# A change to a kernel

A Trainium2 kernel in Tile. Each change is traced through the code before it is run; then its result is given, and at the end why.

## The inputs

From the reference program:

~~~python
kernel_name = 'mk_conv_attn_hybrid_d2_conv_nchw128_04632b'
def setup_inputs(seed: int = 0):
    np.random.seed(seed)
    _w = jnp.asarray
    def _rec_inputs():
        import jax
        import jax.numpy as jnp
        _gk = jax.random.key(seed)
        x = -0.0005207 + 1.001 * jax.random.normal(jax.random.fold_in(_gk, 1), (4, 128, 64, 64), jnp.float32)
        return x
    x = _rec_inputs()
    def _L0_conv_setup():
        import jax, jax.numpy as jnp
        import numpy as np
        B, C, H, W = (4, 128, 64, 64)
        MEDIA_C = 64
        key = jax.random.key(seed)
        ks = jax.random.split(key, 5)
        return {'x': jax.random.normal(ks[0], (B, C, H, W), dtype=jnp.float32), 'wq': jax.random.normal(ks[1], (MEDIA_C, C), dtype=jnp.float32) * (1.0 / np.sqrt(C)), 'wk': jax.random.normal(ks[2], (MEDIA_C, C), dtype=jnp.float32) * (1.0 / np.sqrt(C)), 'wv': jax.random.normal(ks[3], (MEDIA_C, C), dtype=jnp.float32) * (1.0 / np.sqrt(C)), 'wo': jax.random.normal(ks[4], (C, MEDIA_C), dtype=jnp.float32) * (1.0 / np.sqrt(MEDIA_C))}
    _L0_conv_all = _L0_conv_setup()
    _L0_conv_in = {k: v for k, v in _L0_conv_all.items() if k in ('wq', 'wk', 'wv', 'wo', )}
    del _L0_conv_all
    def _L1_attn_setup():
        import jax, jax.numpy as jnp
        import numpy as np
        B, T, C = (4, 4096, 128)
        key = jax.random.key(seed)
        k1, k2, k3, k4 = jax.random.split(key, 4)
        x = jax.random.normal(k1, (B, T, C), dtype=jnp.float32)
        Wq = jax.random.normal(k2, (C, C), dtype=jnp.float32) * C ** (-0.5)
        Wk = jax.random.normal(k3, (C, C), dtype=jnp.float32) * C ** (-0.5)
        Wv = jax.random.normal(k4, (C, C), dtype=jnp.float32) * C ** (-0.5)
        return {'x': x, 'Wq': Wq, 'Wk': Wk, 'Wv': Wv}
    _L1_attn_all = _L1_attn_setup()
    _L1_attn_in = {k: v for k, v in _L1_attn_all.items() if k in ('Wq', 'Wk', 'Wv', )}
    del _L1_attn_all
    def _L1_ffn_setup():
        import jax, jax.numpy as jnp
        import numpy as np
        BN_EPS = 1e-05
        key = jax.random.key(seed)
        k1, k2, k3 = jax.random.split(key, 3)
        B, T, I, H = (64, 2048, 128, 128)
        x = jax.random.normal(k1, (B, T, I), dtype=jnp.float32)
        W = jax.random.normal(k2, (H, I), dtype=jnp.float32) * (1.0 / np.sqrt(I))
        V = jnp.linalg.qr(jax.random.normal(k3, (H, H), dtype=jnp.float32))[0]
        gamma = jnp.ones((H,), dtype=jnp.float32)
        beta = jnp.zeros((H,), dtype=jnp.float32)
        return {'x': x, 'W': W, 'V': V, 'gamma': gamma, 'beta': beta}
    _L1_ffn_all = _L1_ffn_setup()
    _L1_ffn_in = {k: v for k, v in _L1_ffn_all.items() if k in ('W', 'V', 'gamma', 'beta', )}
    del _L1_ffn_all
    return {
        "x": x,
        "L0_conv_wq": _L0_conv_in["wq"],
        "L0_conv_wk": _L0_conv_in["wk"],
        "L0_conv_wv": _L0_conv_in["wv"],
        "L0_conv_wo": _L0_conv_in["wo"],
        "L1_attn_Wq": _L1_attn_in["Wq"],
        "L1_attn_Wk": _L1_attn_in["Wk"],
        "L1_attn_Wv": _L1_attn_in["Wv"],
        "L1_ffn_W": _L1_ffn_in["W"],
        "L1_ffn_V": _L1_ffn_in["V"],
        "L1_ffn_gamma": _L1_ffn_in["gamma"],
        "L1_ffn_beta": _L1_ffn_in["beta"],
    }
~~~

## The kernel

This version passes the check below. Parts that the changes do not touch are left out, as marked.

~~~python
from contextlib import ExitStack
import concourse.bass as bass
import concourse.tile as tile
from concourse import mybir
from concourse.bass import ds, ts
from concourse.masks import make_causal_mask, make_identity
from concourse._compat import with_exitstack
F32 = mybir.dt.float32
AF = mybir.ActivationFunctionType
ALU = mybir.AluOpType
AX = mybir.AxisListType
PSUM = bass.MemoryType.PSUM
P = 128
BLK = 512
CHUNK = 1024
LN_EPS = 1e-5
BN_EPS = 1e-5
@with_exitstack
def general_path(
    ctx: ExitStack,
    tc: tile.TileContext,
    x: bass.AP,
# ... lines 23 to 34 left out
):
    nc = tc.nc
    B, C, N = x.shape
    M = c_wqT.shape[1]
    assert C == P and M == P // 2 and N % CHUNK == 0
    NT = N // P
    NB = N // BLK
    TPB = BLK // P
    const = ctx.enter_context(tc.tile_pool(name="const", bufs=1))
    xpool = ctx.enter_context(tc.tile_pool(name="x", bufs=1))
    xs = xpool.tile([P, B, N], F32, name="xs")
    def load(name, shape, *parts):
        t = const.tile(shape, F32, name=name)
        for dst, src in parts:
            nc.scalar.dma_start(out=dst(t), in_=src)
        return t
# ... lines 51 to 62 left out
    vf = load("vf", [P, P], (whole, f_vT))
    gamma = load("gamma", [P, 1], (whole, f_gamma))
    beta = load("beta", [P, 1], (whole, f_beta))
    ident = const.tile([P, P], F32, name="ident")
    make_identity(nc, ident)
    cmask = const.tile([P, P], F32, name="cmask")
    make_causal_mask(nc, cmask, mask_val=-1e30)
    avg = const.tile([P, P], F32, name="avg")
    nc.gpsimd.memset(avg, 1.0 / C)
    center = const.tile([P, P], F32, name="center")
    nc.vector.tensor_scalar(center, ident, 1.0 / C, None, ALU.subtract)
    def layernorm(b, ps_c, wk, use):
        live = {}
        for s in range(NB + 2):
            if s < NB:
                ps = ps_c.tile([P, 2, BLK], F32, tag="s", name="ln_ps")
                nc.tensor.matmul(ps[:, 0, :], lhsT=center, rhs=xs[:, b, ts(s, BLK)], start=True, stop=True)
                sq = wk.tile([P, BLK], F32, tag="ln_sq", name="ln_sq")
                nc.scalar.activation(sq, ps[:, 0, :], AF.Square)
                live[s] = (ps, sq)
            if 0 <= s - 1 < NB:
                ps, sq = live.pop(s - 1)
                nc.tensor.matmul(ps[:, 1, :], lhsT=avg, rhs=sq, start=True, stop=True)
                var = wk.tile([P, BLK], F32, tag="ln_var", name="ln_var")
                nc.vector.tensor_scalar(var, ps[:, 1, :], LN_EPS, None, ALU.add)
                nc.vector.reciprocal(var, var)
                nc.scalar.activation(var, var, AF.Sqrt)
# ... lines 90 to 94 left out
    with tc.tile_pool(name="qkv", bufs=2) as qkv, tc.tile_pool(name="work", bufs=2) as wk, tc.tile_pool(
        name="prob", bufs=3
    ) as prob, tc.tile_pool(name="probT", bufs=4) as probT, tc.tile_pool(
        name="stat", bufs=8
    ) as stat, tc.tile_pool(name="ps_s", bufs=2, space=PSUM) as ps_s, tc.tile_pool(
        name="ps_t", bufs=2, space=PSUM
    ) as ps_t, tc.tile_pool(name="ps_v", bufs=2, space=PSUM) as ps_v:
        def attention(rows, cols, v, dv, causal, finish):
            halves = dv == M
            items = []
            for i in range(NT):
                keys = (i + 1) * P if causal else N
                nch = -(-keys // CHUNK)
                items += [(i, c, min(CHUNK, keys - c * CHUNK), c == nch - 1) for c in range(nch)]
# ... lines 109 to 112 left out
            for s in range(len(items) + 6):
                if s < len(items):
                    i, c, w, last = items[s]
                    ps = ps_s.tile([P, 2, BLK], F32, tag="s", name="sc")
                    for h in range(-(-w // BLK)):
                        wh = min(BLK, w - h * BLK)
                        part = slice(h * M, h * M + M) if halves else slice(0, P)
                        diag = causal and last and (h + 1) * BLK >= w
                        nc.tensor.matmul(
                            ps[:, h, :wh],
# ... lines 123 to 127 left out
                        if diag:
                            nc.tensor.matmul(ps[:, h, wh - P : wh], lhsT=ident, rhs=cmask, start=False, stop=True)
                    sc = ps.rearrange("p a b -> p (a b)")[:, :w]
                    new = stat.tile([P, 1], F32, tag="neg", name="neg")
                    corr = None
                    if c == 0:
                        nc.vector.tensor_reduce(new, sc, AX.X, ALU.max, negate=True)
                    else:
                        mx = stat.tile([P, 1], F32, tag="mx", name="mx")
                        nc.vector.tensor_reduce(mx, sc, AX.X, ALU.max, negate=True)
                        nc.vector.tensor_tensor(new, mx, neg, ALU.min)
                        corr = stat.tile([P, 1], F32, tag="corr", name="corr")
                        nc.scalar.activation(corr, neg, AF.Exp, bias=new, scale=-1.0)
                    neg = new
                    p = prob.tile([P, CHUNK], F32, tag="p", name="p")
                    nc.scalar.activation(p[:, :w], sc, AF.Exp, bias=new)
                    state[s] = (p, corr)
                if 0 <= s - 2 < len(items):
                    i, c, w, last = items[s - 2]
                    p, corr = state[s - 2]
                    pts = []
                    for h in range(-(-w // BLK)):
                        n = min(TPB, w // P - h * TPB)
                        pt_ps = ps_t.tile([P, TPB, P], F32, tag="t", name="pt_ps")
                        for j in range(n):
                            nc.tensor.transpose(pt_ps[:, j, :], p[:, ts(h * TPB + j, P)], ident)
                        pt = probT.tile([P, TPB, P], F32, tag="pt", name="pt")
                        if h == 0:
                            nc.vector.tensor_copy(pt[:, :n, :], pt_ps[:, :n, :])
                        else:
                            nc.scalar.copy(pt[:, :n, :], pt_ps[:, :n, :])
                        pts += [pt[:, j, :] for j in range(n)]
                    state[s - 2] = (pts, corr)
                if 0 <= s - 3 < len(items):
                    i, c, w, last = items[s - 3]
                    pts, corr = state.pop(s - 3)
                    pv = ps_v.tile([P, BLK], F32, tag="v", name="pv")
# ... lines 165 to 172 left out
                    if c == 0:
                        acc = wk.tile([P, dv + 1], F32, tag="acc", name="acc")
                        nc.vector.tensor_copy(acc, pv[:, : dv + 1])
                    else:
                        nc.vector.scalar_tensor_tensor(
                            acc, in0=acc, scalar=corr, in1=pv[:, : dv + 1], op0=ALU.mult, op1=ALU.add
                        )
                    if last:
                        if i % TPB == 0:
                            grp = wk.tile([P, TPB, dv], F32, tag="grp", name="grp")
                        rec = stat.tile([P, 1], F32, tag="rec", name="rec")
# ... lines 184 to 190 left out
        def conv_layer(b):
            q = qkv.tile([P, N], F32, tag="q", name="q0")
            k = qkv.tile([P, N], F32, tag="k", name="k0")
            v = qkv.tile([P, NT, M + 1], F32, tag="v", name="v0")
            nc.gpsimd.memset(v[:, :, M : M + 1], 1.0)
            for blk in range(NB):
                xb = xs[:, b, ts(blk, BLK)]
                ps = ps_s.tile([P, 2, BLK], F32, tag="s", name="qk_ps")
# ... lines 199 to 202 left out
                vp = ps_t.tile([P, TPB, P], F32, tag="t", name="v_ps")
# ... lines 204 to 206 left out
            def finish(g, o):
                tp = ps_t.tile([P, TPB, P], F32, tag="t", name="oT_ps")
                for j in range(TPB):
                    nc.tensor.transpose(tp[:M, j, :], o[:, j, :], ident)
                oT = wk.tile([M, TPB, P], F32, tag="oT", name="oT")
                nc.scalar.copy(oT, tp[:M])
                op = ps_t.tile([P, BLK], F32, tag="t", name="o_ps")
                nc.tensor.matmul(op, lhsT=wo0, rhs=oT.rearrange("p a b -> p (a b)"), start=True, stop=True)
                xb = xs[:, b, ts(g, BLK)]
                nc.vector.tensor_tensor(xb, op, xb, ALU.add)
            attention(k, q, v, M, False, finish)
        def attn_layer(b):
            q = qkv.tile([P, N], F32, tag="q", name="q1")
            k = qkv.tile([P, N], F32, tag="k", name="k1")
            v = qkv.tile([P, NT, P + 1], F32, tag="v", name="v1")
            nc.gpsimd.memset(v[:, :, P : P + 1], 1.0)
            def project(blk, xhat):
                qp = ps_t.tile([P, BLK], F32, tag="t", name="q_ps")
                nc.tensor.matmul(qp, lhsT=wq1, rhs=xhat, start=True, stop=True)
                nc.scalar.mul(q[:, ts(blk, BLK)], qp, float(P) ** -0.5)
                kp = ps_t.tile([P, BLK], F32, tag="t", name="k_ps")
                nc.tensor.matmul(kp, lhsT=wk1, rhs=xhat, start=True, stop=True)
                nc.vector.tensor_copy(k[:, ts(blk, BLK)], kp)
                vp = ps_t.tile([P, TPB, P], F32, tag="t", name="v_ps")
                for j in range(TPB):
                    nc.tensor.matmul(vp[:, j, :], lhsT=xhat[:, ts(j, P)], rhs=wv1, start=True, stop=True)
                nc.scalar.copy(v[:, ts(blk, TPB), :P], vp)
            layernorm(b, ps_s, wk, project)
            def finish(g, o):
                tp = ps_t.tile([P, TPB, P], F32, tag="t", name="oT_ps")
                for j in range(TPB):
                    nc.tensor.transpose(tp[:, j, :], o[:, j, :], ident)
                xb = xs[:, b, ts(g, BLK)]
                nc.vector.tensor_tensor(xb, tp.rearrange("p a b -> p (a b)"), xb, ALU.add)
            attention(q, k, v, P, True, finish)
        for b in range(B):
# ... lines 243 to 245 left out
    with tc.tile_pool(name="wx", bufs=1) as wxp, tc.tile_pool(name="fwork", bufs=3) as wk:
        wx = wxp.tile([P, N, B], F32, name="wx")
        stats = wxp.tile([P, B * NB, nc.vector.BN_STATS_DIM], F32, name="stats")
        with tc.tile_pool(name="ps_ln", bufs=2, space=PSUM) as ps_ln, tc.tile_pool(
            name="ps_wx", bufs=3, space=PSUM
        ) as ps_wx:
            for b in range(B):
                def project(blk, xhat, b=b):
                    wp = ps_wx.tile([P, BLK], F32, tag="w", name="wx_ps")
                    nc.tensor.matmul(wp, lhsT=wf, rhs=xhat, start=True, stop=True)
                    nc.vector.bn_stats(stats[:, b * NB + blk, :], wp)
                    nc.scalar.copy(wx[:, ts(blk, BLK), b], wp)
                layernorm(b, ps_ln, wk, project)
        mv = wxp.tile([P, nc.vector.BN_AGGR_DIM], F32, name="mv")
        nc.vector.bn_aggr(mv, stats)
        scale = wxp.tile([P, 1], F32, name="scale")
        nc.vector.tensor_scalar(scale, mv[:, 1:2], BN_EPS, None, ALU.add)
        nc.vector.reciprocal(scale, scale)
        nc.scalar.activation(scale, scale, AF.Sqrt)
        nc.vector.tensor_tensor(scale, scale, gamma, ALU.mult)
        shift = wxp.tile([P, 1], F32, name="shift")
        nc.vector.tensor_tensor(shift, mv[:, 0:1], scale, ALU.mult)
        nc.vector.tensor_tensor(shift, beta, shift, ALU.subtract)
        STEPS = BLK // B
        with tc.tile_pool(name="ys", bufs=3) as ysp, tc.tile_pool(
            name="ps_y", bufs=2, space=PSUM
        ) as ps_y, tc.tile_pool(name="ps_o", bufs=2, space=PSUM) as ps_o:
            def preload(kb):
                wn = wk.tile([P, STEPS, B], F32, tag="wn", name="wn")
                nc.vector.tensor_scalar(wn, wx[:, ts(kb, STEPS), :], scale, shift, ALU.mult, ALU.add)
                ps = ps_y.tile([P, STEPS, B], F32, tag="y", name="y_ps")
                nc.tensor.matmul(ps, lhsT=ident, rhs=wn, start=True, stop=False, skip_group_check=True)
                return ps
            nblk = N // STEPS
            prev = None
            nxt = preload(0)
            for kb in range(nblk):
                ps = nxt
                y = ysp.tile([P, STEPS, B], F32, tag="y", name="y")
                for t in range(STEPS):
                    if prev is not None:
                        nc.tensor.matmul(
                            ps[:, t, :], lhsT=vf, rhs=prev, start=False, stop=t == STEPS - 1, skip_group_check=True
                        )
                    nc.scalar.activation(y[:, t, :], ps[:, t, :], AF.Sigmoid)
                    prev = y[:, t, :]
                    if t == STEPS // 2 and kb + 1 < nblk:
                        nxt = preload(kb + 1)
                o = ysp.tile([P, B, STEPS], F32, tag="o", name="o")
                nc.gpsimd.tensor_tensor(o, xs[:, :, ts(kb, STEPS)], y.rearrange("p t b -> p b t"), ALU.add)
                op = ps_o.tile([P, B, P], F32, tag="o", name="oT_ps")
                for b in range(B):
                    nc.tensor.transpose(op[:, b, :], o[:, b, :], ident)
                oT = ysp.tile([P, B, P], F32, tag="oT", name="oT")
                nc.vector.tensor_copy(oT, op)
                nc.sync.dma_start(out=out[:, ts(kb, STEPS), :].rearrange("b n c -> n b c"), in_=oT)
@with_exitstack
def fast_path(
# ... lines 304 to 320 left out
):
    nc = tc.nc
    B, C, N = x.shape
    M = c_wqT.shape[1]
    assert C == P and M == P // 2 and N % CHUNK == 0
    NT = N // P
    NB = N // BLK
    TPB = BLK // P
    SHIFT = 32.0
    LOW, HIGH = 1e-25, 1e25
    WARM, TOL, STEPS = 12, 1e-6, 16
    NCH = N // STEPS
    CPB = BLK // STEPS
    S = nc.vector.STREAM_SQUARE_SIZE
    Q = P // S
    const = ctx.enter_context(tc.tile_pool(name="const", bufs=1))
    xpool = ctx.enter_context(tc.tile_pool(name="x", bufs=1))
    dram = ctx.enter_context(tc.tile_pool(name="dram", bufs=1, space=bass.MemoryType.DRAM))
    dram2 = ctx.enter_context(tc.tile_pool(name="dram2", bufs=2, space=bass.MemoryType.DRAM))
    xs = xpool.tile([P, B, N], F32, name="xs")
    x2 = dram.tile([B, N, P], F32, name="x2")
    def load(engine, name, shape, *parts):
        t = const.tile(shape, F32, name=name)
        for dst, src in parts:
            engine.dma_start(out=dst(t), in_=src)
        return t
# ... lines 347 to 355 left out
    ident = const.tile([P, P], F32, name="ident")
    make_identity(nc, ident)
    ones = const.tile([P, 1], F32, name="ones")
    nc.gpsimd.memset(ones, 1.0)
    nshift = const.tile([P, 1], F32, name="nshift")
    nc.gpsimd.memset(nshift, -SHIFT)
    mhalf = const.tile([P, TPB], F32, name="mhalf")
    nc.gpsimd.memset(mhalf, -0.5)
    minus = const.tile([P, P], F32, name="minus")
    nc.vector.tensor_scalar(minus, ident, -1.0, None, ALU.mult)
    fold = const.tile([P, P], F32, name="fold")
    nc.vector.tensor_reduce(
        fold[:, :S], ident.rearrange("p (q r) -> p r q", r=S), AX.X, ALU.add
    )
    for q in range(1, Q):
        nc.vector.tensor_copy(fold[:, ts(q, S)], fold[:, :S])
    quarter = const.tile([P, TPB, Q], F32, name="quarter")
    for j in range(TPB):
        nc.vector.tensor_reduce(quarter[:, j], ident.rearrange("p (q r) -> p q r", r=S), AX.X, ALU.add)
    wf = const.tile([P, P], F32, name="wf")
    vf = const.tile([P, P], F32, name="vf")
    gamma = const.tile([P, 1], F32, name="gamma")
    beta = const.tile([P, 1], F32, name="beta")
    wo2 = load(nc.gpsimd, "wo2", [P, P], (top, c_woT), (bottom, c_woT))
    wqT = load(nc.gpsimd, "wqT", [P, P], (whole, a_wqT))
    wkT = load(nc.gpsimd, "wkT", [P, P], (whole, a_wkT))
    wv1 = load(nc.gpsimd, "wv1", [P, P], (whole, a_wv))
    good = const.tile([P, 1], F32, name="good")
    g1 = const.tile([P, P], F32, name="g1")
    recs = const.tile([P, 2, B, NT], F32, name="recs")
    stats = const.tile([P, B * NB - 1, nc.vector.BN_STATS_DIM], F32, name="stats")
    ends = const.tile([P, 9], F32, name="ends")
    nc.gpsimd.memset(ends[:, 0:1], float((B * NB - 1) * BLK))
    spare = const.tile([P, 1], F32, name="spare")
    def rsqrt(y, var, z):
        nc.gpsimd.tensor_tensor(y, var, mhalf[:, : y.shape[-1]], ALU.pow)
        nc.vector.tensor_tensor(z, y, y, ALU.mult)
        nc.vector.tensor_tensor(z, z, var, ALU.mult)
        nc.vector.tensor_scalar(z, z, -0.5, 1.5, ALU.mult, ALU.add)
        nc.vector.tensor_tensor(y, y, z, ALU.mult)
    with tc.tile_pool(name="batch", bufs=1) as batch, tc.tile_pool(name="rows", bufs=2) as rowp, tc.tile_pool(
        name="prob", bufs=4
    ) as prob, tc.tile_pool(name="work", bufs=2) as wk, tc.tile_pool(name="stat", bufs=4) as stat, tc.tile_pool(
        name="ps_s", bufs=2, space=PSUM
    ) as ps_s, tc.tile_pool(name="ps_a", bufs=1, space=PSUM) as ps_a, tc.tile_pool(
        name="ps_m", bufs=2, space=PSUM
    ) as ps_m:
        def misc(name):
            return ps_m.tile([P, BLK], F32, tag="m", name=name)
        wp = misc("warm_ps")
        for _ in range(12):
            nc.tensor.matmul(wp[:, :P], lhsT=ident, rhs=ident, start=True, stop=True)
        def form():
            gp = misc("g_ps")
            nc.tensor.matmul(gp[:, :P], lhsT=wqT, rhs=wkT, start=True, stop=True)
            nc.vector.tensor_copy(g1, gp[:, :P])
        def load_rest():
            for t, src in ((wf, f_wT), (vf, f_vT), (gamma, f_gamma), (beta, f_beta)):
                nc.gpsimd.dma_start(out=t, in_=src)
        class Batch:
            pass
# ... lines 417 to 419 left out
        def cols0(b, m):
            bt = bs[b]
            if m == 0:
                bt.kr = batch.tile([P, 2, N // 2], F32, tag="kr", name="kr")
                bt.swap = batch.tile([P, N // 2], F32, tag="swap", name="swap")
                bt.v = batch.tile([P, NT, M], F32, tag="v", name="v0")
            for h, w in enumerate((wqk, wkq)):
                ps = misc("kr_ps")
                nc.tensor.matmul(ps, lhsT=w, rhs=xs[:, b, ts(m + h * NB // 2, BLK)], start=True, stop=True)
                if h:
                    nc.scalar.copy(bt.kr[:, h, ts(m, BLK)], ps)
                else:
                    nc.vector.tensor_copy(bt.kr[:, h, ts(m, BLK)], ps)
                rows, keys = slice(M - h * M, P - h * M), slice(h * M, h * M + M)
                nc.sync.dma_start(out=bt.swap[keys, ts(m, BLK)], in_=bt.kr[rows, h, ts(m, BLK)])
        def vals0(b, m):
            ps = misc("v_ps")
            for h in range(2):
                nc.tensor.matmul(
                    ps[h * M : h * M + M], lhsT=wv0, rhs=xs[:, b, ts(m + h * NB // 2, BLK)], start=True, stop=True
                )
            vT = wk.tile([P, BLK], F32, tag="vT", name="vT")
            nc.scalar.copy(vT, ps)
            return vT
        def vals0_by_tokens(b, m, vT):
            ps = misc("vT_ps")
            for j in range(TPB):
                nc.tensor.transpose(ps[:, ts(j, P)], vT[:, ts(j, P)], ident)
            v = bs[b].v.rearrange("p (h t) c -> p t h c", h=2)[:, ts(m, TPB)]
            nc.scalar.copy(v, ps.rearrange("p (t h c) -> p t h c", h=2, c=M))
        def rows0(b, g):
            h, m = g // (NB // 2), g % (NB // 2)
            bt = bs[b]
            half = [bt.swap, bt.swap]
            half[1 - h] = bt.kr[:, h]
            bt.next.append([half[i][i * M : i * M + M, ts(m, BLK)] for i in range(2)])
        def tokens0(b, g):
            nc.sync.dma_start(
                out=xs[:, b, ts(g, BLK)].rearrange("p (j c) -> p j c", c=P),
                in_=xT[b, ts(g, BLK)].rearrange("(j p) c -> p j c", p=P),
            )
        def rows1(b, g):
            ps = misc("r_ps")
            nc.tensor.matmul(ps, lhsT=g1, rhs=bs[b].xhT[:, ts(g, BLK)], start=True, stop=True)
            r = rowp.tile([P, BLK], F32, tag="r", name="rows1")
            nc.vector.tensor_copy(r, ps)
            bs[b].next.append(r)
        def project(layer, b, g, agg, den):
            dp = misc("den_ps")
            rec = recs[:, layer, b, ts(g, TPB)]
            if layer:
                sq = wk.tile([P, TPB * Q, S], F32, tag="sq", name="sq")
                nc.vector.transpose(out=sq.rearrange("p a b -> p (a b)"), in_=den)
                part = stat.tile([P, TPB * Q], F32, tag="part", name="part")
                nc.vector.tensor_reduce(part, sq, AX.X, ALU.add)
                nc.tensor.matmul(dp[:, : TPB * Q], lhsT=fold, rhs=part, start=True, stop=True)
                own = stat.tile([P, TPB, Q], F32, tag="own", name="own")
                nc.vector.tensor_tensor(
                    own, dp[:, : TPB * Q].rearrange("p (j q) -> p j q", q=Q), quarter, ALU.mult
                )
                nc.vector.tensor_reduce(rec, own, AX.X, ALU.add)
            else:
                for j in range(TPB):
                    nc.tensor.transpose(dp[:, ts(j, P)], den[:, ts(j, P)], ident)
                nc.vector.tensor_reduce(rec, dp.rearrange("p (j k) -> p j k", k=P), AX.X, ALU.add)
            nc.vector.reciprocal(rec, rec)
            op = misc("o_ps")
            for j in range(TPB):
                nc.tensor.matmul(
                    op[:, ts(j, P)], lhsT=agg[:, ts(j, P)], rhs=wv1 if layer else wo2, start=True, stop=True
                )
            for j in range(TPB):
                t = xs[:, b, ds(g * BLK + j * P, P)]
                nc.vector.scalar_tensor_tensor(
                    t, in0=op[:, ts(j, P)], scalar=rec[:, j : j + 1], in1=t, op0=ALU.mult, op1=ALU.add
                )
        def normed(b, g, dst):
            st = stat.tile([P, TPB, nc.vector.BN_STATS_DIM], F32, tag="st", name="ln_st")
            mv = stat.tile([P, TPB, nc.vector.BN_AGGR_DIM], F32, tag="mv", name="ln_mv")
# ... lines 499 to 501 left out
            var = stat.tile([P, TPB], F32, tag="var", name="ln_var")
            nc.vector.tensor_scalar(var, mv[:, :, 1], LN_EPS, None, ALU.add)
            y = stat.tile([P, TPB], F32, tag="rstd", name="ln_rstd")
            rsqrt(y, var, stat.tile([P, TPB], F32, tag="z", name="ln_z"))
# ... lines 506 to 508 left out
                )
        def transposed(src, dst, name, engine):
            ps = misc(name)
            for j in range(TPB):
                nc.tensor.transpose(ps[:, ts(j, P)], src[:, j], ident)
            engine(dst, ps)
        def in_range():
            r = recs.rearrange("p l b t -> p (l b t)")
            r2 = wk.tile([P, BLK], F32, tag="den", name="r2")[:, : 2 * B * NT]
            nc.vector.tensor_scalar(r2, r, LOW, None, ALU.is_ge)
            nc.vector.tensor_scalar(r, r, HIGH, None, ALU.is_le)
            nc.vector.tensor_tensor(r, r, r2, ALU.mult)
            nc.vector.tensor_reduce(good, r, AX.X, ALU.add)
        def ahead():
            mv = stat.tile([P, nc.vector.BN_AGGR_DIM], F32, tag="mv1", name="mv1")
            nc.vector.bn_aggr(mv, stats)
            nc.vector.tensor_copy(ends[:, 1:2], mv[:, 0:1])
            nc.vector.tensor_tensor(ends[:, 2:3], mv[:, 1:2], ends[:, 0:1], ALU.mult)
        def finish0(b, g):
            agg, den = bs[b].agg, bs[b].den
            def norm():
                if g == 0:
                    bs[b].xh = batch.tile([P, NT, P], F32, tag="xh", name="xh")
                    bs[b].xhT = batch.tile([P, N], F32, tag="xhT", name="xhT")
                normed(b, g, bs[b].xh[:, ts(g, TPB)])
            yield 2, lambda: (project(0, b, g, agg, den), norm())
            fill.append(
                lambda: transposed(bs[b].xh[:, ts(g, TPB)], bs[b].xhT[:, ts(g, BLK)], "xhT_ps", nc.scalar.copy)
            )
        def finish1(b, g):
            agg, den = bs[b].agg, bs[b].den
            mem = {}
            final = b == B - 1 and g == NB - 1
            def warm(n, rhs):
                ps = ps_s.tile([P, 2 * BLK], F32, tag="s", name="warm_ps")
                for _ in range(n):
                    nc.tensor.matmul(ps[:, : BLK // 2].rearrange("p (a c) -> p a c", c=P) if len(rhs.shape) == 3 else ps[:, : BLK // 2], lhsT=ident, rhs=rhs, start=True, stop=True)
            def first():
                if final:
                    nc.scalar.activation(spare, agg[:, 0:1], AF.Sigmoid)
                project(1, b, g, agg, den)
                if final:
                    warm(9, agg[:, : BLK // 2])
                nc.sync.dma_start(
                    out=x2[b, ts(g, BLK)].rearrange("(j p) c -> p j c", p=P),
                    in_=xs[:, b, ts(g, BLK)].rearrange("p (j c) -> p j c", c=P),
                )
                mem["xh"] = wk.tile([P, TPB, P], F32, tag="xh2", name="xh2")
                normed(b, g, mem["xh"])
            def second():
                mem["xhT"] = wk.tile([P, BLK], F32, tag="xhT2", name="xhT2")
# ... lines 560 to 563 left out
                sq = wk.tile([P, Q, TPB, S], F32, tag="sqT", name="sqT")
# ... lines 565 to 567 left out
                by_c = dram2.tile([Q, S, Q, P], F32, tag="by_c", name="by_c")
# ... lines 569 to 572 left out
                    )
                nc.sync.dma_start(out=mem["xhT"], in_=by_c.rearrange("c r q k -> (c r) (q k)"))
            def third():
                wp = misc("wx_ps")
                nc.tensor.matmul(wp, lhsT=wf, rhs=mem["xhT"], start=True, stop=True)
                if b == B - 1 and g == NB - 1:
                    in_range()
                nc.vector.bn_stats(ends[:, 3:] if final else stats[:, b * NB + g], wp)
                if b == B - 1 and g == NB - 2:
                    ahead()
                to = xs[:, b, ts(g, BLK)]
                if final:
                    nc.scalar.copy(to.rearrange("p (s c) -> p s c", c=CPB), wp.rearrange("p (c s) -> p s c", s=STEPS))
                    warm(6, to[:, : BLK // 2])
                else:
                    nc.scalar.copy(
                        to.rearrange("p (s j q u) -> p s j q u", q=Q, j=TPB, s=STEPS),
                        wp.rearrange("p (q j u s) -> p s j q u", q=Q, j=TPB, s=STEPS),
                    )
            yield 1, first
            yield 3, second
            yield 1 if final else 4, third
        class Item:
            pass
        items, blocks = [], []
        def block(layer, b, g, pairs):
            blocks.append((layer, b, g))
            for k, tiles in enumerate(pairs):
                it = Item()
                it.layer, it.b, it.g, it.tiles = layer, b, g, tiles
                it.first, it.last = k == 0, k == len(pairs) - 1
                items.append(it)
        for b in range(B):
            for g in range(NB):
                block(0, b, g, [((t, 0, BLK), (t + NT // 2, 0, BLK)) for t in range(NT // 2)])
            for g in range(NB):
                full = [((t, 0, BLK), (t + 1, 0, BLK)) for t in range(0, TPB * g, 2)]
                d = [(TPB * g + r, r * P, BLK - r * P) for r in range(TPB)]
                block(1, b, g, full + [(d[0], d[1]), (d[2], d[3])])
        def scores(it):
            ps = ps_s.tile([P, 2 * BLK], F32, tag="s", name="s_ps")
# ... lines 614 to 616 left out
            for h, (t, q0, n) in enumerate(it.tiles):
                if it.layer == 0:
                    part = slice(h * M, h * M + M)
                    for c in range(2):
                        nc.tensor.matmul(
                            ps[c * M : c * M + M, off : off + n],
                            lhsT=bs[it.b].kr[part, h, ds(t % (NT // 2) * P + c * M, M)],
                            rhs=rows[h],
                            start=True,
                            stop=True,
                        )
                else:
                    lhsT, rhs = bs[it.b].xhT[:, ts(t, P)], rows[:, q0:]
                    nc.tensor.matmul(ps[:, off : off + n], lhsT=lhsT, rhs=rhs, start=True, stop=True)
                it.at.append((t, q0, n, off))
                off += n
            it.p = prob.tile([P, 2 * BLK], F32, tag="p", name="p")
            if it.layer == 0:
                nc.scalar.activation(it.p[:, :off], ps[:, :off], AF.Exp, bias=nshift)
            else:
                nc.scalar.activation(it.p[:, :off], ps[:, :off], AF.Exp, scale=float(P) ** -0.5)
                for t, q0, n, o in it.at:
                    if t >= TPB * it.g:
                        nc.gpsimd.affine_select(
                            out=it.p[:, o : o + P],
                            in_=it.p[:, o : o + P],
# ... lines 643 to 648 left out
        def sums(it):
            if it.first:
                bs[it.b].dsum = wk.tile([P, 2, BLK], F32, tag="dsum", name="dsum")
            it.den = den = bs[it.b].dsum
            if all(n == BLK for _, _, n, _ in it.at):
                flat = den.rearrange("p a b -> p (a b)")
                if it.first:
                    nc.vector.tensor_copy(flat, it.p)
                else:
                    nc.vector.tensor_tensor(flat, flat, it.p, ALU.add)
                return
            for h, (t, q0, n, o) in enumerate(it.at):
                if it.first:
                    if q0:
                        nc.gpsimd.memset(den[:, h, :q0], 0.0)
                    nc.vector.tensor_copy(den[:, h, q0:], it.p[:, o : o + n])
                else:
                    nc.vector.tensor_tensor(den[:, h, q0:], den[:, h, q0:], it.p[:, o : o + n], ALU.add)
        def values(it):
            bt = bs[it.b]
            if it.first:
                bt.acc = ps_a.tile([P, 2, BLK], F32, tag="a", name="acc")
            for h, (t, q0, n, o) in enumerate(it.at):
                if it.layer == 0:
                    for r in range(2):
                        part = slice(r * M, r * M + M)
                        nc.tensor.matmul(
# ... lines 676 to 678 left out
                            start=it.first,
                            stop=it.last,
                        )
                else:
                    nc.tensor.matmul(
                        bt.acc[:, 0, q0:],
                        lhsT=bt.xh[:, t],
                        rhs=it.p[:, o : o + n],
                        start=it.first and h == 0,
                        stop=it.last and h == 1,
                    )
            if it.last:
                bt.agg = wk.tile([P, BLK], F32, tag="agg", name="agg")
                if it.layer == 0:
                    half = wk.tile([P, 2, BLK], F32, tag="half", name="half")
                    nc.scalar.copy(half, bt.acc)
                    nc.vector.tensor_tensor(bt.agg, half[:, 0], half[:, 1], ALU.add)
                else:
                    nc.scalar.copy(bt.agg, bt.acc[:, 0])
                bt.den = wk.tile([P, BLK], F32, tag="den", name="den")
                nc.vector.tensor_tensor(bt.den, it.den[:, 0], it.den[:, 1], ALU.add)
        waiting = []
        fill = []
        def push(slot, chain):
            step = next(chain, None)
            if step:
                waiting.append((slot + step[0], step[1], chain))
        def keys(b, m):
            mem = []
            return [
                lambda: cols0(b, m),
                lambda: mem.append(vals0(b, m)),
                lambda: vals0_by_tokens(b, m, mem[0]),
            ]
        parts = [keys(0, m) for m in range(NB // 2)]
        for task in parts[0][:2] + parts[1][:1] + parts[0][2:]:
            task()
        SKEW = 2
        side = parts[1][1:] + parts[2] + parts[3] + [form]
        def rows():
            if blocks:
                layer, b, g = blocks.pop(0)
                (rows1 if layer else rows0)(b, g)
                if layer == 0:
                    started.append((b, g))
        def tokens():
            while started:
                b, g = started.pop(0)
                tokens0(b, g)
                if g == 2 and b + 1 < B:
                    nc.gpsimd.tensor_copy(
                        xs[:, b + 1].rearrange("p (k n) -> p k n", n=CHUNK)[:, :, 0], bs[b].agg[:, : N // CHUNK]
                    )
                    for k in range(N // CHUNK):
                        nc.sync.dma_start(out=xs[:, b + 1, ts(k, CHUNK)], in_=x[b + 1, :, ts(k, CHUNK)])
# ... lines 734 to 736 left out
        for s in range(len(items) + SKEW + 16):
            if s < len(items):
                it = items[s]
                if it.first:
                    bs[it.b].rows = bs[it.b].next.pop(0)
                    if it.layer and it.g == 1 and it.b + 1 < B:
                        for m in range(NB // 2):
                            side += keys(it.b + 1, m)
                scores(it)
            if 0 <= s - SKEW < len(items):
                it = items[s - SKEW]
                values(it)
                if it.last:
                    rows()
                    tokens()
                    if fill:
                        fill.pop(0)()
                    push(s, (finish1 if it.layer else finish0)(it.b, it.g))
            if s < len(items):
                sums(items[s])
            due = [w for w in waiting if w[0] <= s]
            if due:
# ... lines 759 to 761 left out
                push(s, w[2])
            elif side:
                side.pop(0)()
                if not side and items[s].b == 0 and items[s].layer == 0:
                    tokens()
                    load_rest()
        assert not waiting and not side and not fill
    with tc.tile_pool(name="xr", bufs=1) as xrp, tc.tile_pool(name="y", bufs=2) as yp, tc.tile_pool(
        name="ps_y", bufs=1, space=PSUM
    ) as ps_y, tc.tile_pool(name="ps_r", bufs=4, space=PSUM) as ps_r:
        HALVES = NCH // P
        by_chunk = lambda t: t.rearrange("b (h q s) c -> b h q s c", q=P, s=STEPS)
        xr = xrp.tile([P, B, HALVES, STEPS, P], F32, name="xr")
        for b in range(B):
            for h in range(HALVES):
                nc.sync.dma_start(out=xr[:, b, h], in_=by_chunk(x2)[b, h])
        mv = xrp.tile([P, nc.vector.BN_AGGR_DIM], F32, name="mv")
        nc.vector.bn_aggr(mv, ends)
        scale = xrp.tile([P, 1], F32, name="scale")
        var = xrp.tile([P, 1], F32, name="var")
        nc.vector.tensor_scalar(var, mv[:, 1:2], BN_EPS, None, ALU.add)
        rsqrt(scale, var, xrp.tile([P, 1], F32, name="z"))
        nc.vector.tensor_tensor(scale, scale, gamma, ALU.mult)
        shift = xrp.tile([P, 1], F32, name="shift")
        nc.vector.tensor_tensor(shift, mv[:, 0:1], scale, ALU.mult)
        nc.vector.tensor_tensor(shift, beta, shift, ALU.subtract)
        by_step = xs.rearrange("p b (g s c) -> p b s g c", s=STEPS, c=CPB)
        start = xrp.tile([P, B, NCH + 1], F32, name="start")
        nc.gpsimd.memset(start[:, :, 0:1], 0.0)
        prev = [None] * B
        grid = lambda t: t.rearrange("p (g c) -> p g c", c=CPB)
        pair = lambda t: t.rearrange("p (h q) -> p h q", q=P)
        assert HALVES * TPB == NB
        early = xrp.tile([P, B, TPB, NCH], F32, name="early")
        late = xs.rearrange("p b (r h k q) -> p b k r h q", h=HALVES, r=TPB, q=P)
        def states(b, s):
            return pair(early[:, b, s]) if s < TPB else late[:, b, s // TPB - 1, s % TPB]
        def step(b, s):
            wx = by_step[:, b, s % STEPS]
            if s == -1:
                y = start[:, b, 1:]
            elif s < 0:
                y = yp.tile([P, NCH], F32, tag=f"y{b}", name="y")
            else:
                y = states(b, s)
            if prev[b] is None:
                nc.scalar.activation(grid(y), wx, AF.Sigmoid, scale=scale, bias=shift)
            else:
                ps = ps_y.tile([P, NCH], F32, tag=f"y{b}", name="y_ps")
                nc.tensor.matmul(ps if s < 1 else pair(ps), lhsT=vf, rhs=prev[b], start=True, stop=True)
                z = yp.tile([P, NCH], F32, tag=f"z{b}", name="z")
                nc.vector.scalar_tensor_tensor(
                    grid(z), in0=wx, scalar=scale, in1=grid(ps), op0=ALU.mult, op1=ALU.add
                )
                nc.scalar.activation(y, z if s < 0 else pair(z), AF.Sigmoid, bias=shift)
            prev[b] = start[:, b, :NCH] if s == -1 else y
        for s in range(-WARM, STEPS):
            for b in range(B):
                step(b, s)
        def residual(b):
            for h in range(HALVES):
                for s0 in range(0, STEPS, TPB):
                    part = slice(s0 - TPB, s0 + TPB)
                    ps = ps_r.tile([P, TPB, P], F32, tag="r", name="yT_ps")
                    for j in range(TPB):
                        nc.tensor.transpose(ps[:, j], states(b, s0 + j)[:, h], ident)
                    t = xr[:, b, h, ds(s0, TPB)]
                    nc.vector.tensor_tensor(t, t, ps, ALU.add)
                    if s0 % (2 * TPB):
                        nc.sync.dma_start(out=by_chunk(out)[b, h, :, part], in_=xr[:, b, h, part])
        for b in range(B - 1):
            residual(b)
        gap = xrp.tile([P, B], F32, name="gap")
        for b in range(B):
            ps = ps_y.tile([P, NCH], F32, tag=f"y{b}", name="gap_ps")
            nc.tensor.matmul(pair(ps), lhsT=ident, rhs=prev[b], start=True, stop=False)
            nc.tensor.matmul(ps, lhsT=minus, rhs=start[:, b, 1:], start=False, stop=True)
            sq = yp.tile([P, NCH], F32, tag=f"y{b}", name="sq")
            nc.scalar.activation(sq, ps, AF.Square, accum_out=gap[:, b : b + 1])
        count = xrp.tile([P, B + 1], F32, name="count")
        nc.vector.tensor_scalar(count[:, :B], gap, TOL * TOL, None, ALU.is_le)
        nc.vector.tensor_copy(count[:, B:], good)
        total = xrp.tile([P, 1], F32, name="total")
        nc.vector.tensor_reduce(total, count, AX.X, ALU.add)
        tp = ps_y.tile([1, 1], F32, tag="y0", name="tp")
        nc.tensor.matmul(tp, lhsT=total, rhs=ones, start=True, stop=True)
        nc.vector.tensor_scalar(flag, tp, P * (B + 2 * B * NT) - 0.5, None, ALU.is_lt)
        residual(B - 1)
def kernel(
# ... lines 851 to 862 left out
):
# ... lines 864 to 866 left out
    x = np.asarray(x)
    b, c, h, w = x.shape
    def flipped(a):
        return np.ascontiguousarray(np.asarray(a).T)
# ... lines 871 to 886 left out
    }
    nc = bacc.Bacc("TRN2", target_bir_lowering=False, num_devices=1)
    ins = {
        n: nc.dram_tensor(n, a.shape, mybir.dt.from_np(a.dtype), kind="ExternalInput").ap() for n, a in arrays.items()
    }
    y = nc.dram_tensor("out_x", (b, h * w, c), F32, kind="ExternalOutput").ap()
    layer0 = [ins[n] for n in ("in_x", "in_c_wqT", "in_c_wkT", "in_c_wvT", "in_c_woT")]
    ffn = [ins[n] for n in ("in_f_wT", "in_f_vT", "in_f_gamma", "in_f_beta")]
    with tile.TileContext(nc) as tc:
        with tc.tile_pool(name="flag", bufs=1) as fp:
            flag = fp.tile([1, 1], mybir.dt.int32, name="flag")
# ... lines 898 to 905 left out
~~~

## The check

Each version is built for the chip and then run in the instruction-level simulator with its race detector on. The run must end, and the outputs must be finite and agree with the reference within bounds. A version can fail by a data race, a semaphore race, a deadlock, NaN or inf, wrong values, a read of memory that it has not written, or a refusal by the build. The simulator fills memory that was never written with NaN and refuses most reads of bytes that still belong to an earlier tile. Tile gives a tile its slot at its first write; tiles of one tag take their slots in the order in which the code first writes them, while other ready work may be reordered; a deadlock over slots is found when the kernel is built. The race detector takes semaphore waits and drains, with what follows from them, as order. Queue order serves between TensorE's matmuls and transposes, except in the row-tile case below; on another engine it does not order a compute instruction's write after an earlier compute instruction's read, whatever the distance. It also counts as data races, when nothing orders them, two engines on one PSUM bank and 32-partition quadrant, reads included; two matmuls from different row tiles of one tiling mode into one bank and quadrant; and two Pool instructions in which different Q7 cores both read or both write the same 16 partitions, the cores being counted from each operand's start partition. A wait on an engine's compute instruction covers its earlier compute instructions. Most reads of SBUF or PSUM bytes last written under another tensor's name are refused, padding included.

## Change 1, to the kernel above

~~~diff
--- before.py
+++ after.py
@@ -328,7 +328,7 @@
     TPB = BLK // P
     SHIFT = 32.0
     LOW, HIGH = 1e-25, 1e25
-    WARM, TOL, STEPS = 12, 1e-6, 16
+    WARM, TOL, STEPS = 11, 1e-6, 16
     NCH = N // STEPS
     CPB = BLK // STEPS
     S = nc.vector.STREAM_SQUARE_SIZE
@@ -380,12 +380,15 @@
     wqT = load(nc.gpsimd, "wqT", [P, P], (whole, a_wqT))
     wkT = load(nc.gpsimd, "wkT", [P, P], (whole, a_wkT))
     wv1 = load(nc.gpsimd, "wv1", [P, P], (whole, a_wv))
-    good = const.tile([P, 1], F32, name="good")
+    good = const.tile([P, 2], F32, name="good")
     g1 = const.tile([P, P], F32, name="g1")
     recs = const.tile([P, 2, B, NT], F32, name="recs")
     stats = const.tile([P, B * NB - 1, nc.vector.BN_STATS_DIM], F32, name="stats")
     ends = const.tile([P, 9], F32, name="ends")
     nc.gpsimd.memset(ends[:, 0:1], float((B * NB - 1) * BLK))
+    point5 = const.tile([P, 1], F32, name="point5")
+    nc.gpsimd.memset(point5, 0.5)
+    v_half = const.tile([P, 1], F32, name="v_half")
     spare = const.tile([P, 1], F32, name="spare")
     def rsqrt(y, var, z):
         nc.gpsimd.tensor_tensor(y, var, mhalf[:, : y.shape[-1]], ALU.pow)
@@ -405,6 +408,10 @@
         wp = misc("warm_ps")
         for _ in range(12):
             nc.tensor.matmul(wp[:, :P], lhsT=ident, rhs=ident, start=True, stop=True)
+        def form_half():
+            hp = misc("h_ps")
+            nc.tensor.matmul(hp[:, 0:1], lhsT=vf, rhs=point5, start=True, stop=True)
+            nc.vector.tensor_copy(v_half, hp[:, 0:1])
         def form():
             gp = misc("g_ps")
             nc.tensor.matmul(gp[:, :P], lhsT=wqT, rhs=wkT, start=True, stop=True)
@@ -512,13 +519,14 @@
             for j in range(TPB):
                 nc.tensor.transpose(ps[:, ts(j, P)], src[:, j], ident)
             engine(dst, ps)
-        def in_range():
+        def in_range(last):
             r = recs.rearrange("p l b t -> p (l b t)")
-            r2 = wk.tile([P, BLK], F32, tag="den", name="r2")[:, : 2 * B * NT]
+            r = r[:, -TPB:] if last else r[:, :-TPB]
+            r2 = wk.tile([P, BLK], F32, tag="den", name="r2")[:, : r.shape[-1]]
             nc.vector.tensor_scalar(r2, r, LOW, None, ALU.is_ge)
             nc.vector.tensor_scalar(r, r, HIGH, None, ALU.is_le)
             nc.vector.tensor_tensor(r, r, r2, ALU.mult)
-            nc.vector.tensor_reduce(good, r, AX.X, ALU.add)
+            nc.vector.tensor_reduce(good[:, 1:2] if last else good[:, 0:1], r, AX.X, ALU.add)
         def ahead():
             mv = stat.tile([P, nc.vector.BN_AGGR_DIM], F32, tag="mv1", name="mv1")
             nc.vector.bn_aggr(mv, stats)
@@ -576,10 +584,11 @@
                 wp = misc("wx_ps")
                 nc.tensor.matmul(wp, lhsT=wf, rhs=mem["xhT"], start=True, stop=True)
                 if b == B - 1 and g == NB - 1:
-                    in_range()
+                    in_range(True)
                 nc.vector.bn_stats(ends[:, 3:] if final else stats[:, b * NB + g], wp)
                 if b == B - 1 and g == NB - 2:
                     ahead()
+                    in_range(False)
                 to = xs[:, b, ts(g, BLK)]
                 if final:
                     nc.scalar.copy(to.rearrange("p (s c) -> p s c", c=CPB), wp.rearrange("p (c s) -> p s c", s=STEPS))
@@ -714,7 +723,7 @@
         for task in parts[0][:2] + parts[1][:1] + parts[0][2:]:
             task()
         SKEW = 2
-        side = parts[1][1:] + parts[2] + parts[3] + [form]
+        side = parts[1][1:] + parts[2] + parts[3] + [form, form_half]
         def rows():
             if blocks:
                 layer, b, g = blocks.pop(0)
@@ -785,6 +794,8 @@
         shift = xrp.tile([P, 1], F32, name="shift")
         nc.vector.tensor_tensor(shift, mv[:, 0:1], scale, ALU.mult)
         nc.vector.tensor_tensor(shift, beta, shift, ALU.subtract)
+        shift_half = xrp.tile([P, 1], F32, name="shift_half")
+        nc.vector.tensor_tensor(shift_half, shift, v_half, ALU.add)
         by_step = xs.rearrange("p b (g s c) -> p b s g c", s=STEPS, c=CPB)
         start = xrp.tile([P, B, NCH + 1], F32, name="start")
         nc.gpsimd.memset(start[:, :, 0:1], 0.0)
@@ -805,7 +816,7 @@
             else:
                 y = states(b, s)
             if prev[b] is None:
-                nc.scalar.activation(grid(y), wx, AF.Sigmoid, scale=scale, bias=shift)
+                nc.scalar.activation(grid(y), wx, AF.Sigmoid, scale=scale, bias=shift_half)
             else:
                 ps = ps_y.tile([P, NCH], F32, tag=f"y{b}", name="y_ps")
                 nc.tensor.matmul(ps if s < 1 else pair(ps), lhsT=vf, rhs=prev[b], start=True, stop=True)
@@ -838,7 +849,7 @@
             nc.tensor.matmul(ps, lhsT=minus, rhs=start[:, b, 1:], start=False, stop=True)
             sq = yp.tile([P, NCH], F32, tag=f"y{b}", name="sq")
             nc.scalar.activation(sq, ps, AF.Square, accum_out=gap[:, b : b + 1])
-        count = xrp.tile([P, B + 1], F32, name="count")
+        count = xrp.tile([P, B + 2], F32, name="count")
         nc.vector.tensor_scalar(count[:, :B], gap, TOL * TOL, None, ALU.is_le)
         nc.vector.tensor_copy(count[:, B:], good)
         total = xrp.tile([P, 1], F32, name="total")
~~~

### Trace

1. The hunks, in order.
- `WARM` goes from 12 to 11, so `step` runs for s = -11..15.
- `good` widens to [P, 2].
- `point5` [P, 1] (Pool memset to 0.5) and `v_half` [P, 1] are new const tiles.
- `form_half` is new: a `misc` PSUM tile (tag "m"), one matmul reading `vf` and `point5`, and a Vector copy into `v_half`.
- `in_range(last)` splits `recs` into the last TPB columns and the rest, using tag "den" in `wk` and one column of `good` each.
- `third` calls `in_range(True)` at the final group and `in_range(False)` after `ahead()` at g = NB - 2.
- `side` ends in `[form, form_half]`.
- `shift_half` is a new `xrp` tile: shift + `v_half`.
- The first sigmoid takes `bias=shift_half`.
- `count` widens to [P, B + 2].

2. `WARM` = 11. At s = -11, `by_step[:, b, s % STEPS]` uses index 5, and at s = -1 index 15. The range still passes through s = -1, where `start[:, b, 1:]` is written, and `prev[b] is None` holds only at s = -11. Tags `y{b}` and `z{b}` rotate over two bufs as before, with one step fewer. Indices are in range.

3. `good` and `count`. B = 4 and NT = 32, so `recs` flattens to 2·4·32 = 256 columns. `r[:, :-TPB]` has 252 columns and `r[:, -TPB:]` has 4. With all in range, `good` holds 252 and 4 per partition. `count[:, B:]` is [P, 2], the same shape as `good`. The total is 128·(4 + 256), and the threshold `P * (B + 2 * B * NT) - 0.5` still fits.

4. Does `in_range(False)` read a reciprocal that is not yet written? It is called in `third` for b = 3, g = 6. The excluded columns are layer 1, b = 3, t = 28..31, which is exactly group 7. Every other group's `project` was traced earlier, since `first` precedes `third` in each chain and the chains run in block order. `in_range(True)` runs in group 7's `third`, after that group's `project`. The in-place writes touch disjoint columns, so no column is turned into a 0/1 flag before its value is used.

5. Does the extra "den" tile starve the tag? Group 6's `third` falls 1 + 3 + 4 = 8 slots or a little more after its last values. Block 7 has 14 + 2 = 16 items, so its own `bt.den` comes later. The r2 tile is used by a few adjacent Vector instructions and then released; group 6's `den` was consumed in `first`. With two slots there is no cycle.

6. `shift_half` needs `v_half`. Its writer is `nc.vector.tensor_copy(v_half, hp[:, 0:1])`, traced far ahead of the tail, and the tile is in `const`, still open there. That edge is sound if `form_half` itself has sound operands.

7. `form_half` operands: `lhsT=vf` is [128, 128], and `rhs=point5` is [128, 1] in SBUF, giving one PSUM column of one bank, start and stop set. The legality is fine. `point5` is memset before the function is defined. Who writes `vf`, and when? In `fast_path` it is only `vf = const.tile([P, P], F32, name="vf")`. The one printed writer is `load_rest`: `for t, src in ((wf, f_wT), (vf, f_vT), ...)` with `nc.gpsimd.dma_start(out=t, in_=src)`.

8. When does `load_rest` run relative to `form_half`? NB = 8, so `parts` has four lists of three. `side` is 2 + 3 + 3 + 2 = 10 tasks. The loop has `elif side: side.pop(0)()`, followed by `if not side and items[s].b == 0 and items[s].layer == 0:` then `tokens()` and `load_rest()`.
- s = 0: nothing is due, so the first task pops and nine remain.
- s = 5: the sixth task pops; `load_rest` does not run.
- s = 8: `form` pops; one remains, so the test on `side` fails.
- s = 9: `form_half` pops and is called; it traces the matmul on `vf`. Only after the call is `side` empty, and `load_rest()` then traces the DMA into `vf`.
A layer 0 block has NT // 2 = 16 items, so the first chain is pushed at s = 15 + 2 = 17. No earlier due task shifts this.

9. Can Tile put the DMA ahead of the matmul? Dependencies come from tile access history in traced order. The read is traced first and the DMA second, making the DMA a write after a read: it must wait for the matmul. No schedule that keeps this edge lets the read see loaded data. Moreover, a tile receives its slot at its first write, so at the matmul `vf` has never been written at all.

10. Could an unseen line write `vf` earlier? Lines 347 to 355 precede the creation of `vf`. Lines 417 to 419 and 734 to 736 are left out; nothing printed suggests that they load it, and the printed `load_rest` is its loader. Before the change this order was harmless: `form` reads only `wqT` and `wkT`, both loaded in the prologue, and `vf` was first read in the tail's `step`.

11. What would the read give? `vf` would be unwritten memory, filled with NaN, which would run into `v_half`, `shift_half` and every first sigmoid. The read itself comes first. A builder may also reject a tile read before any write; either form is the same read of unwritten memory, met at the `form_half` matmul.

12. Weighing: the numerics of the shorter warm-up, the count split and the tag use hold. The certain fault, on every schedule, is `form_half` reading `vf` one statement before `load_rest` fills it. The forecast is failure by a read of memory never written, with a build refusal or NaN as less likely labels for the same fault.

Verdict before the run: it reads memory that it has not written, or goes out of bounds (chance of passing: 4 in 100).

### Result

The version read memory that it had not written, or went out of bounds.

~~~text
RuntimeError: Attempt to read data for sbuf tensor vf_111 (id: 19) accessed memory that's uninitialized
~~~

## Trying a fix

Step 8 found this fault: tensor `vf_111` (id 19) in the message is `vf`, which the `form_half` matmul reads at s = 9 before `load_rest` loads it. A repair must trace that read after the load; calling `form_half` inside `load_rest` ties them directly.

~~~diff
--- before.py
+++ after.py
@@ -420,4 +420,5 @@
             for t, src in ((wf, f_wT), (vf, f_vT), (gamma, f_gamma), (beta, f_beta)):
                 nc.gpsimd.dma_start(out=t, in_=src)
+            form_half()
         class Batch:
             pass
@@ -724,5 +725,5 @@
             task()
         SKEW = 2
-        side = parts[1][1:] + parts[2] + parts[3] + [form, form_half]
+        side = parts[1][1:] + parts[2] + parts[3] + [form]
         def rows():
             if blocks:
~~~

`side` returns to nine tasks, so `load_rest` runs at s = 8 after `form`, and the matmul becomes a read after the DMA write that Tile orders. The one `misc` tile is freed by the copy into `v_half`, and the load waits on no PSUM slot, so no cycle forms. A remaining risk is the shorter warm-up or the split count, neither of which the failed run reached. Both look sound. Chance of passing: 91 in 100.

The patched version passed the check.

The run confirms that `vf` is loaded before the `form_half` matmul reads it; the patched version was not run on a chip. The patch cures the fault and keeps the whole change. It gives up the separate `side` slot for `form_half`, whose matmul now waits for the load. By the code, a call in `ahead` should serve too, since `v_half` is first read in the tail; that was not run.

## Why change 1 failed

Outside a run-time loop, a tile holds data only for reads traced after its writer. Tile keeps the traced order of a read and a later write, so a load called afterwards cannot supply the read. Before the change, the printed reads of `vf` in `fast_path` were all in the tail's `step`.

A chip would meet the fault too: the code's order would give the matmul whatever bytes lay in that SBUF slot.

The trace in hindsight. The forecast was right, and by the true cause. Step 8 decided it by running the task list by hand; step 9 closed the escape through reordering.

Two wordings are false. Step 8 says "Only after the call is `side` empty"; in `side.pop(0)()` the pop empties it before the call, and what comes after the call is the test. Step 12 says "one statement before `load_rest` fills it"; the `if` test and `tokens()` stand between.

Step 10 rested partly on left-out lines, assuming that none loads `vf`; the message settles that none did so in time. The patched version keeps `WARM` at 11 and the split `in_range`, so steps 2 to 5 agree with its pass.

To carry over. When a change adds a read of a tile or moves one earlier, find the write that fills the tile and see which of the two is traced first; where a task list decides that, count its trips.
